# Source-chunk numbers packed eight to a word for the last layer's PE loop, with repeated PE waits thinned out

A Trainium2 kernel in raw Bass, reviewed for correctness before it was run.

## The reference

~~~python
import numpy as np
import jax
import jax.numpy as jnp
def _softmax(x, axis=-1):
    return jax.nn.softmax(x, axis=axis)
def _gelu(x):
    return jax.nn.gelu(x, approximate=True)
def _silu(x):
    return jax.nn.silu(x)
def _sigmoid(x):
    return jax.nn.sigmoid(x)
def _layernorm(x, axis=-1, eps=1e-05):
    m = jnp.mean(x, axis=axis, keepdims=True)
    v = jnp.var(x, axis=axis, keepdims=True)
    return (x - m) / jnp.sqrt(v + eps)
def _scatter_add(tgt, idx, src, axis=0):
    return tgt.at[idx].add(src)
def _segment_sum(src, seg, n):
    return jax.ops.segment_sum(src, seg, n)
kernel_name = 'mk_gnn_preln_d4_gnn_r16_73e607'
def setup_inputs(seed: int=0):
    np.random.seed(seed)
    _w = jnp.asarray
    def _rec_inputs():
        import jax
        import jax.numpy as jnp
        _gk = jax.random.key(seed)
        x = -8.776e-05 + 1 * jax.random.normal(jax.random.fold_in(_gk, 1), (625, 512), jnp.float32)
        _s = jax.random.randint(jax.random.fold_in(_gk, 2), (5000,), 0, 625, jnp.int32)
        _d = jax.random.randint(jax.random.fold_in(_gk, 3), (5000,), 0, 625, jnp.int32)
        _loop = jnp.arange(625, dtype=jnp.int32)
        src = jnp.concatenate([_s, _d, _loop])
        dst = jnp.concatenate([_d, _s, _loop])
        _o = jnp.argsort(dst, stable=True)
        src = src[_o]
        dst = dst[_o]
        edge_attr_64 = 0.000279952 + 1.00013 * jax.random.normal(jax.random.fold_in(_gk, 11), (10625, 64), jnp.float32)
        edge_type_2 = jax.random.randint(jax.random.fold_in(_gk, 14), (10625,), 0, 2, jnp.int32)
        return (x, src, dst, edge_attr_64, edge_type_2)
    x, src, dst, edge_attr_64, edge_type_2 = _rec_inputs()
    def _L0_gnn_setup():
        import jax, jax.numpy as jnp
        import numpy as np
        NUM_RELATIONS = 2
        NUM_BASES = 30
        HIDDEN = 512
        N_NODES = 625
        N_EDGES = 10000
        def rgcn_gate_layer(x, row, col, edge_type, basis, att, gate_w, root, bias):
            H = x.shape[1]
            w = jnp.einsum('rb,bio->rio', att, basis)
            x_j = x[col]
            msgs = []
            for r in range(NUM_RELATIONS):
                gate = jax.nn.sigmoid(x_j @ gate_w[r, :, 0])
                msgs.append(gate[:, None] * x_j @ w[r])
            msg = jnp.where((edge_type == 0)[:, None], msgs[0], msgs[1])
            agg = jax.ops.segment_sum(msg, row, num_segments=x.shape[0])
            return agg + x @ root + bias
        key = jax.random.key(seed)
        ks = jax.random.split(key, 16)
        H, R, B = (HIDDEN, NUM_RELATIONS, NUM_BASES)
        bound = 1.0 / np.sqrt(B * H)
        u = lambda k, shape: jax.random.uniform(k, shape, jnp.float32, -bound, bound)
        inp = {'x': jax.random.normal(ks[0], (N_NODES, H), jnp.float32), 'edge_index': jax.random.randint(ks[1], (2, N_EDGES), 0, N_NODES, jnp.int32), 'edge_type': jax.random.randint(ks[2], (N_EDGES,), 0, R, jnp.int32), 'basis1': u(ks[3], (B, H, H)), 'att1': u(ks[4], (R, B)), 'gate_w1': u(ks[5], (R, H, 1)), 'root1': u(ks[6], (H, H)), 'bias1': u(ks[7], (H,)), 'basis2': u(ks[8], (B, H, H)), 'att2': u(ks[9], (R, B)), 'gate_w2': u(ks[10], (R, H, 1)), 'root2': u(ks[11], (H, H)), 'bias2': u(ks[12], (H,))}
        return inp
    _L0_gnn_all = _L0_gnn_setup()
    _L0_gnn_in = {k: v for k, v in _L0_gnn_all.items() if k in ('basis1', 'att1', 'gate_w1', 'root1', 'bias1', 'basis2', 'att2', 'gate_w2', 'root2', 'bias2')}
    del _L0_gnn_all
    def _L1_gnn_setup():
        import jax, jax.numpy as jnp
        import numpy as np
        N_NODES = 6250
        N_EDGES = 50000
        DIM = 512
        key = jax.random.key(seed)
        k1, k2, k3, k4 = jax.random.split(key, 4)
        scale = 1.0 / np.sqrt(DIM)
        embedding = jax.random.normal(k1, (N_NODES, DIM), dtype=jnp.float32)
        edge_index = jax.random.randint(k2, (2, N_EDGES), 0, N_NODES, dtype=jnp.int64)
        W_gcn = jax.random.normal(k3, (DIM, DIM), dtype=jnp.float32) * scale
        b_gcn = jnp.zeros((DIM,), dtype=jnp.float32)
        W_dense = jax.random.normal(k4, (DIM, DIM), dtype=jnp.float32) * scale
        b_dense = jnp.zeros((DIM,), dtype=jnp.float32)
        return {'embedding': embedding, 'edge_index': edge_index, 'W_gcn': W_gcn, 'b_gcn': b_gcn, 'W_dense': W_dense, 'b_dense': b_dense}
    _L1_gnn_all = _L1_gnn_setup()
    _L1_gnn_in = {k: v for k, v in _L1_gnn_all.items() if k in ('W_gcn', 'b_gcn', 'W_dense', 'b_dense')}
    del _L1_gnn_all
    def _L2_gnn_setup():
        import jax, jax.numpy as jnp
        import numpy as np
        N_NODES = 1250
        N_EDGES = 20000
        HIDDEN = 512
        EDGE_DIM = 64
        LN_EPS = 1e-05
        def mish(x):
            return x * jnp.tanh(jax.nn.softplus(x))
        key = jax.random.key(seed)
        ks = jax.random.split(key, 8)
        s = lambda fan_in: 1.0 / np.sqrt(fan_in)
        return {'x': jax.random.normal(ks[0], (N_NODES, HIDDEN), dtype=jnp.float32), 'edge_index': jax.random.randint(ks[1], (2, N_EDGES), 0, N_NODES, dtype=jnp.int64), 'edge_attr': jax.random.normal(ks[2], (N_EDGES, EDGE_DIM), dtype=jnp.float32), 'W1': jax.random.normal(ks[3], (2 * HIDDEN + EDGE_DIM, HIDDEN), dtype=jnp.float32) * s(2 * HIDDEN + EDGE_DIM), 'b1': jnp.zeros((HIDDEN,), dtype=jnp.float32), 'W2': jax.random.normal(ks[4], (HIDDEN, HIDDEN), dtype=jnp.float32) * s(HIDDEN), 'b2': jnp.zeros((HIDDEN,), dtype=jnp.float32), 'W3': jax.random.normal(ks[5], (2 * HIDDEN, HIDDEN), dtype=jnp.float32) * s(2 * HIDDEN), 'b3': jnp.zeros((HIDDEN,), dtype=jnp.float32), 'W4': jax.random.normal(ks[6], (HIDDEN, HIDDEN), dtype=jnp.float32) * s(HIDDEN), 'b4': jnp.zeros((HIDDEN,), dtype=jnp.float32), 'gamma': jnp.ones((HIDDEN,), dtype=jnp.float32), 'beta': jnp.zeros((HIDDEN,), dtype=jnp.float32)}
    _L2_gnn_all = _L2_gnn_setup()
    _L2_gnn_in = {k: v for k, v in _L2_gnn_all.items() if k in ('W1', 'b1', 'W2', 'b2', 'W3', 'b3', 'W4', 'b4', 'gamma', 'beta')}
    del _L2_gnn_all
    def _L3_gnn_setup():
        import jax, jax.numpy as jnp
        import numpy as np
        N_NODES = 625
        N_EDGES = 10000
        D_FEAT = 512
        OUT_CH = 512
        key = jax.random.key(seed)
        k1, k2, k3, k4 = jax.random.split(key, 4)
        x = jax.random.normal(k1, (N_NODES, D_FEAT), dtype=jnp.float32)
        edge_index = jax.random.randint(k2, (N_EDGES, 2), 0, N_NODES, dtype=jnp.int64)
        W = jax.random.normal(k3, (OUT_CH, 2 * D_FEAT), dtype=jnp.float32) / np.sqrt(2 * D_FEAT)
        b = jax.random.normal(k4, (OUT_CH,), dtype=jnp.float32) * 0.01
        return {'x': x, 'edge_index': edge_index, 'num_local_nodes': N_NODES, 'W': W, 'b': b}
    _L3_gnn_all = _L3_gnn_setup()
    _L3_gnn_in = {k: v for k, v in _L3_gnn_all.items() if k in ('W', 'b')}
    del _L3_gnn_all
    return {'x': x, 'src': src, 'dst': dst, 'edge_attr_64': edge_attr_64, 'edge_type_2': edge_type_2, 'L0_gnn_basis1': _L0_gnn_in['basis1'], 'L0_gnn_att1': _L0_gnn_in['att1'], 'L0_gnn_gate_w1': _L0_gnn_in['gate_w1'], 'L0_gnn_root1': _L0_gnn_in['root1'], 'L0_gnn_bias1': _L0_gnn_in['bias1'], 'L0_gnn_basis2': _L0_gnn_in['basis2'], 'L0_gnn_att2': _L0_gnn_in['att2'], 'L0_gnn_gate_w2': _L0_gnn_in['gate_w2'], 'L0_gnn_root2': _L0_gnn_in['root2'], 'L0_gnn_bias2': _L0_gnn_in['bias2'], 'L1_gnn_W_gcn': _L1_gnn_in['W_gcn'], 'L1_gnn_b_gcn': _L1_gnn_in['b_gcn'], 'L1_gnn_W_dense': _L1_gnn_in['W_dense'], 'L1_gnn_b_dense': _L1_gnn_in['b_dense'], 'L2_gnn_W1': _L2_gnn_in['W1'], 'L2_gnn_b1': _L2_gnn_in['b1'], 'L2_gnn_W2': _L2_gnn_in['W2'], 'L2_gnn_b2': _L2_gnn_in['b2'], 'L2_gnn_W3': _L2_gnn_in['W3'], 'L2_gnn_b3': _L2_gnn_in['b3'], 'L2_gnn_W4': _L2_gnn_in['W4'], 'L2_gnn_b4': _L2_gnn_in['b4'], 'L2_gnn_gamma': _L2_gnn_in['gamma'], 'L2_gnn_beta': _L2_gnn_in['beta'], 'L3_gnn_W': _L3_gnn_in['W'], 'L3_gnn_b': _L3_gnn_in['b']}
def reference(x, src, dst, edge_attr_64, edge_type_2, L0_gnn_basis1, L0_gnn_att1, L0_gnn_gate_w1, L0_gnn_root1, L0_gnn_bias1, L0_gnn_basis2, L0_gnn_att2, L0_gnn_gate_w2, L0_gnn_root2, L0_gnn_bias2, L1_gnn_W_gcn, L1_gnn_b_gcn, L1_gnn_W_dense, L1_gnn_b_dense, L2_gnn_W1, L2_gnn_b1, L2_gnn_W2, L2_gnn_b2, L2_gnn_W3, L2_gnn_b3, L2_gnn_W4, L2_gnn_b4, L2_gnn_gamma, L2_gnn_beta, L3_gnn_W, L3_gnn_b):
    import jax
    import jax.numpy as jnp
    def _L0_gnn_ref(x, edge_index, edge_type, basis1, att1, gate_w1, root1, bias1, basis2, att2, gate_w2, root2, bias2):
        import jax, jax.numpy as jnp
        import numpy as np
        NUM_RELATIONS = 2
        NUM_BASES = 30
        HIDDEN = 512
        N_NODES = 625
        N_EDGES = 10000
        def rgcn_gate_layer(x, row, col, edge_type, basis, att, gate_w, root, bias):
            H = x.shape[1]
            w = jnp.einsum('rb,bio->rio', att, basis)
            x_j = x[col]
            msgs = []
            for r in range(NUM_RELATIONS):
                gate = jax.nn.sigmoid(x_j @ gate_w[r, :, 0])
                msgs.append(gate[:, None] * x_j @ w[r])
            msg = jnp.where((edge_type == 0)[:, None], msgs[0], msgs[1])
            agg = jax.ops.segment_sum(msg, row, num_segments=x.shape[0])
            return agg + x @ root + bias
        row, col = (edge_index[0], edge_index[1])
        h = jax.nn.relu(rgcn_gate_layer(x, row, col, edge_type, basis1, att1, gate_w1, root1, bias1))
        out = rgcn_gate_layer(h, row, col, edge_type, basis2, att2, gate_w2, root2, bias2)
        return out
    def _L1_gnn_ref(embedding, edge_index, W_gcn, b_gcn, W_dense, b_dense):
        import jax, jax.numpy as jnp
        import numpy as np
        N_NODES = 6250
        N_EDGES = 50000
        DIM = 512
        N = embedding.shape[0]
        loop = jnp.arange(N, dtype=edge_index.dtype)
        src = jnp.concatenate([edge_index[0], loop])
        dst = jnp.concatenate([edge_index[1], loop])
        deg = jax.ops.segment_sum(jnp.ones_like(dst, dtype=embedding.dtype), dst, num_segments=N)
        dinv = jnp.where(deg > 0, jax.lax.rsqrt(deg), 0.0)
        norm = dinv[src] * dinv[dst]
        h = embedding @ W_gcn
        msg = h[src] * norm[:, None]
        agg = jax.ops.segment_sum(msg, dst, num_segments=N) + b_gcn
        return agg @ W_dense + b_dense
    def _L2_gnn_ref(x, edge_index, edge_attr, W1, b1, W2, b2, W3, b3, W4, b4, gamma, beta):
        import jax, jax.numpy as jnp
        import numpy as np
        N_NODES = 1250
        N_EDGES = 20000
        HIDDEN = 512
        EDGE_DIM = 64
        LN_EPS = 1e-05
        def mish(x):
            return x * jnp.tanh(jax.nn.softplus(x))
        src, dst = (edge_index[0], edge_index[1])
        edge_feat = jnp.concatenate([x[src], x[dst], edge_attr], axis=-1)
        h = mish(edge_feat @ W1 + b1)
        messages = mish(h @ W2 + b2)
        agg = jax.ops.segment_sum(messages, dst, num_segments=x.shape[0])
        u = mish(jnp.concatenate([x, agg], axis=-1) @ W3 + b3)
        out = u @ W4 + b4
        y = x + out
        mu = jnp.mean(y, axis=-1, keepdims=True)
        var = jnp.mean(jnp.square(y - mu), axis=-1, keepdims=True)
        return (y - mu) * jax.lax.rsqrt(var + LN_EPS) * gamma + beta
    def _L3_gnn_ref(x, edge_index, num_local_nodes, W, b):
        import jax, jax.numpy as jnp
        import numpy as np
        N_NODES = 625
        N_EDGES = 10000
        D_FEAT = 512
        OUT_CH = 512
        src = edge_index[:, 0]
        tgt = edge_index[:, 1]
        x_i = x[src]
        x_j = x[tgt]
        x_ij = jnp.concatenate([x_i, x_j], axis=1)
        m_ij = jax.nn.relu(x_ij @ W.T + b)
        out = jax.ops.segment_sum(m_ij, src, num_segments=num_local_nodes)
        return out
    edge_index = jnp.stack([src, dst])
    edge_index_t = jnp.stack([src, dst], axis=1)
    h = jnp.maximum(_layernorm(x, axis=-1), 0.0)
    x = x + _L0_gnn_ref(h, edge_index, edge_type_2, L0_gnn_basis1, L0_gnn_att1, L0_gnn_gate_w1, L0_gnn_root1, L0_gnn_bias1, L0_gnn_basis2, L0_gnn_att2, L0_gnn_gate_w2, L0_gnn_root2, L0_gnn_bias2)
    h = jnp.maximum(_layernorm(x, axis=-1), 0.0)
    x = x + _L1_gnn_ref(h, edge_index, L1_gnn_W_gcn, L1_gnn_b_gcn, L1_gnn_W_dense, L1_gnn_b_dense)
    h = jnp.maximum(_layernorm(x, axis=-1), 0.0)
    x = x + _L2_gnn_ref(h, edge_index, edge_attr_64, L2_gnn_W1, L2_gnn_b1, L2_gnn_W2, L2_gnn_b2, L2_gnn_W3, L2_gnn_b3, L2_gnn_W4, L2_gnn_b4, L2_gnn_gamma, L2_gnn_beta)
    h = jnp.maximum(_layernorm(x, axis=-1), 0.0)
    x = x + _L3_gnn_ref(h, edge_index_t, 625, L3_gnn_W, L3_gnn_b)
    return x
_drawn_inputs = setup_inputs
def setup_inputs(seed=0):
    import zlib
    import numpy as np
    out = dict(_drawn_inputs(seed))
    spreads = {'L1_gnn_b_gcn': (0.0, 0.1),
     'L1_gnn_b_dense': (0.0, 0.1),
     'L2_gnn_b1': (0.0, 0.1),
     'L2_gnn_b2': (0.0, 0.1),
     'L2_gnn_b3': (0.0, 0.501),
     'L2_gnn_b4': (0.0, 0.311),
     'L2_gnn_gamma': (1.0, 0.2),
     'L2_gnn_beta': (0.0, 0.1)}
    factors = {'L0_gnn_basis1': 8.0,
     'L0_gnn_att1': 8.0,
     'L0_gnn_gate_w1': 8.0,
     'L0_gnn_root1': 8.0,
     'L0_gnn_bias1': 8.0,
     'L0_gnn_basis2': 8.0,
     'L0_gnn_att2': 8.0,
     'L0_gnn_gate_w2': 23.375,
     'L0_gnn_root2': 8.0,
     'L0_gnn_bias2': 8.0,
     'L3_gnn_b': 4.4}
    for name, (base, spread) in spreads.items():
        noise = np.random.default_rng([zlib.crc32(name.encode()), seed]).standard_normal(out[name].shape)
        drawn = base * np.exp(spread * noise) if base else spread * noise
        out[name] = jnp.asarray(drawn.astype(out[name].dtype))
    for name, factor in factors.items():
        out[name] = (out[name] * factor).astype(out[name].dtype)
    return out
~~~

## The kernel before

This version passed the check below.

Parts that the change does not touch are left out, as marked.

~~~python
import itertools
from contextlib import ExitStack
import numpy as np
import concourse.bass as bass
from concourse import mybir
F32 = mybir.dt.float32
F32R = mybir.dt.float32r
BF16 = mybir.dt.bfloat16
FP16 = mybir.dt.float16
I32 = mybir.dt.int32
ALU = mybir.AluOpType
ACT = mybir.ActivationFunctionType
AX_X = mybir.AxisListType.X
P = 128
N = 625
E = 10625
D = 512
ED = 64
NB = 30
NT = -(-N // P)
NP = NT * P
KT = D // P
ET = -(-E // P)
HALF = NP // 2
SUB = 28
PACK = 4096.0
QROWS = P
EPS = 1e-5
CLAMP = 1e9
NG = NT + 1
NS = ET + NT - 2
SC = NS + 1
REC = 4 + ED
ROUND = 12582912.0
KIND = 1024.0
LOW = 1
PART = NS // 3
assert ET == 3 * SUB and NS == 3 * PART and PART * P < PACK and (PACK + 1) * PART * P < 2**24 and NB * 4 <= QROWS
TAIL = NP - 512
SPREAD = (N - (NT - 1) * P) // 16 * 16
def gnn_stack(nc, a, out):
    ctx = ExitStack()
    with ctx:
        def sb(name, shape, dt, where=ctx):
            return where.enter_context(nc.sbuf_tensor(name, shape, dt))
        TURN = (2, 3)
        sems = {}
        def sem(name):
            if name not in sems:
                sems[name] = nc.alloc_semaphore(name)
            return sems[name]
        def end_phase(kept=()):
            nc.clear_and_free_semaphores([sems.pop(n) for n in list(sems)
                                            if n not in kept and not n.startswith("norm_")])
            nc.all_engine_barrier()
        def above_zero(v):
            return not isinstance(v, int) or v > 0
        def dram(name, shape, dt=F32):
            return nc.dram_tensor(name, shape, dt, kind="Internal").ap()
        w1_dram = dram("w1_scratch", (8, P, D))
        w2_dram = dram("w2_scratch", (8, (KT - LOW) * P // 4, D))
        tables = [[dram(f"table_{l}_{s}", (NP, D)) for s in "ij"] for l in (2, 3)]
        rec3_dram = dram("rec3_scratch", (P * SC, REC))
        rec5_dram = dram("rec5_scratch", (P * SC, 2))
        PS = ctx.enter_context(nc.psum_tensor("PS", [P, 8, 512], F32))
        x_rows = sb("x_rows", [P, NT, D], F32)
        h_rows = sb("h_rows", [P, NT, D], F32)
        hT = sb("hT", [P, KT, NP], F32)
        ident = sb("ident", [P, P], F32)
        slot_of_col = sb("slot_of_col", [P, P], F32)
        chunk_of = sb("chunk_of", [1, 2, SC], I32)
        two = sb("two", [P, 1], F32)
        stats = sb("stats", [P, NT, 6], F32)
        moments = sb("moments", [P, NT, 2], F32)
        small = sb("small", [P, 8, 2 * NT], F32)
        small2 = sb("small2", [P, 5, NT], F32)
        def newton_rsqrt(dve, name, n, v, r0, tmp, r):
            nc.vector.tensor_tensor(tmp, r0, r0, ALU.mult).then_inc(sem(name), 1)
            dve.wait_ge(sem(name), n + 1)
            nc.vector.tensor_tensor(r, tmp, v, ALU.mult).then_inc(sem(name), 1)
            dve.wait_ge(sem(name), n + 2)
            nc.vector.tensor_scalar(tmp, r, -0.5, 1.5, ALU.mult, ALU.add).then_inc(sem(name), 1)
            dve.wait_ge(sem(name), n + 3)
            nc.vector.tensor_tensor(r, r0, tmp, ALU.mult).then_inc(sem(name), 1)
            dve.wait_ge(sem(name), n + 4)
        var_eps, ln_var, rs0, rtmp, rstd = (small[:, j, 0:NT] for j in range(5))
# ... lines 87 to 134 left out
        rec5_src = sb("rec5_src", [P, ET, 2], F32)
        slot_row = sb("slot_row", [P, 2, ET], I32)
        counts_rec = sb("counts_rec", [P, 2 * NT * NP], F32)
        rec = counts_rec[:, 0:SC * REC].rearrange("p (t w) -> p t w", t=SC)
        wide = sb("wide", [P, 2 * KT * D], F32)
        w2 = wide[:, 0:KT * D].rearrange("p (k o) -> p k o", k=KT)
        early = ctx.enter_context(ExitStack())
        with early:
            RING1, RING2, COLS1, COLS2, STAGE, HOT = 4, 8, 32, 24, 6, 6
            part_of = lambda p: slice(SUB * p, SUB * (p + 1))
            pairs_of = lambda h, cols: len(range(h, cols // 2, STAGE // 2))
            counts = [counts_rec[:, NT * NP * r:NT * NP * (r + 1)].rearrange("p (c n) -> p c n", c=NT) for r in range(2)]
            w_rel = [sb("w_rel0", [P, 2, KT, D], F32, early), wide[:].rearrange("p (r k o) -> p r k o", r=2, k=KT)]
            ring1 = sb("ring1", [P, RING1, 4 * D], F32, early)
            ring2 = sb("ring2", [P, RING2, LOW * D], F32, early)
            y_more = sb("y_more", [P, 2, D], F32, early)
            stage = sb("stage", [P, STAGE, D], F32, early)
            root = sb("root", [P, KT, D], F32, early)
            rows_in = sb("rows_in", [P, 4, D], F32, early)
            packed = sb("packed", [P, NT, NP], F32, early)
            ones_part = sb("ones_part", [P, NP], F32, early)
            is_slot = sb("is_slot", [P, HOT, P], FP16, early)
            is_src = sb("is_src", [P, HOT, NP], FP16, early)
            words = sb("words", [1, SC // 8], I32, early)
            node_of_col = sb("node_of_col", [P, NP], FP16, early)
            idx = sb("idx", [P, ET, 2], I32, early)
            ends = sb("ends", [P, 2, ET], F32, early)
            kind = sb("kind", [P, ET], F32, early)
            att_col = [sb(f"att_col{l}", [QROWS, 2], F32, early) for l in range(2)]
            quarter = sb("quarter", [QROWS, 4], F32, early)
            mixer = [sb(f"mixer{l}", [QROWS, 32], F32, early) for l in range(2)]
            att2 = sb("att2", [P, 2 * NB], F32, early)
            gate_cols = sb("gate_cols", [P, KT, 4], F32, early)
            bgcn_col = sb("bgcn_col", [P, KT], F32, early)
            rec3_src = sb("rec3_src", [P, SUB, REC], F32, early)
            place = sb("place", [P, 2, ET], F32, early)
            etype = slot_row[:, 0, :]
            bgcn_rep = stage[:, 0, :].rearrange("p (k n) -> p k n", k=KT)
            shift_row = ones_part[:, 0:D]
            earlier = sb("earlier", [P, P], BF16, early)
            earlier_tile = sb("earlier_tile", [P, ET + 1], BF16, early)
            one_col = sb("one_col", [P, 1], BF16, early)
            sort_space = wide
            sort_at = list(itertools.accumulate([0, NG * P, NG * ET, NG * (ET + 1), 2 * ET, 2 * ET, 2 * ET, 2 * SC, 2 * NG, 2 * NG, 2 * NG, NG, 2 * ET, 4 * SC, SC // 8, D // 2]))
            part = lambda j: sort_space[:, sort_at[j]:sort_at[j + 1]]
            per_tile = part(0).bitcast(BF16).rearrange("p (d k q) -> p d k q", d=2, k=NG)
# ... lines 181 to 188 left out
            words_f, none = part(13), part(14).bitcast(BF16)
            blank = ring2[:].rearrange("p b o -> p (b o)")[:, 0:SC // 2 * REC]
            adj = ring1[:, 0:2, :].rearrange("p b o -> p (b o)")[:, 0:NT * NP].rearrange("p (c n) -> p c n", c=NT)
            w_gcnT, w_dense = (ring2[:, 4 * j:4 * j + 4, :] for j in range(2))
# ... lines 193 to 195 left out
            def y(r, c):
                n = 2 * c + r
                return y_more[:, n, :] if n < 2 else ring1[:, 3 - (n - 2) // 4, (n - 2) % 4 * D:((n - 2) % 4 + 1) * D]
            def y_first(r, c):
                n = 2 * c + r
                return y_more[:, n, :] if n < 2 else root[:, n - 2, :] if n < 2 + KT else ring1[:, 3, (n - 2 - KT) * D:(n - 1 - KT) * D]
            bias1, bias2, bdense_row, b1_row = (rows_in[:, j, :] for j in range(4))
            deg, ln_deg, dinv0, dtmp, dinv = (small2[:, j, :] for j in range(5))
            SIDE, SORT_BANK, MOVE_BANK = 7, 5, 6
            TAIL_OF = lambda c: (5, c * TAIL) if c < 4 else (6, 0)
            SORT_RING, SORT_W = HOT * NP // (P + 2 * SC), P + 2 * SC
            hots = is_src[:].rearrange("p b n -> p (b n)")[:, 0:SORT_RING * SORT_W].rearrange("p (b n) -> p b n", b=SORT_RING)
            tails = PS[:, 5:7, :].rearrange("p b (u o) -> p (b u) o", o=TAIL)
            NCOLS = COLS1 + COLS2
            MIX_FIRST, MIX_SORT, MIX_COUNT = 2, range(2, 80, 4), tuple(t - (t == 57) for t in (1 + 33 * k // 10 for k in range(26)))
            SORT_MIXED = MIX_FIRST + len(MIX_SORT)
            COUNT_MIXED = SORT_MIXED + len(MIX_COUNT)
# ... lines 213 to 216 left out
            LATE = (0, 0, 0, 0, 2, 2, 1, 1, 1, 1)
            late_at = [COUNT_MIXED + sum(LATE[:n]) for n in range(len(Y0) + 1)]
            LATE_MIX = {n: range(late_at[n], late_at[n + 1]) for n in range(len(Y0))}
            slot_of = [n % 4 if n < late_at[2 + KT] else (n - late_at[2 + KT]) % 3 for n in range(NCOLS)]
            times = [slot_of[:n].count(slot_of[n]) for n in range(NCOLS)]
            last_in = [max((m for m in range(n) if slot_of[m] == slot_of[n]), default=None) for n in range(NCOLS)]
            W1_BEFORE, LOW_FROM, BLANK_AFTER = 37, 40, 14
            piece = lambda n: ("mix1", n) if n < COLS1 else ("mix2", n - COLS1)
            SUM2_BEFORE_H1 = (16, 11, 11, 11, 11)
            assert late_at[-1] == NCOLS and COLS1 < W1_BEFORE and sum(SUM2_BEFORE_H1) <= 2 * NB
            side = {}
            block = early.enter_context(nc.Block())
            @block.tensor
            def _(pe):
# ... lines 231 to 281 left out
                def turn_rows(c, bank):
                    for k in range(KT):
                        m = nc.tensor.transpose(PS[:, bank, k * P:(k + 1) * P], h_rows[:, c, k * P:(k + 1) * P], ident[:])
                    m.then_inc(sem("side_mm"), 1)
                def gates(l, chunks, bank):
                    for n, c in enumerate(chunks):
                        for k in range(KT):
# ... lines 289 to 354 left out
                for n in Y0_LATE:
                    r, c = Y0[n]
                    if n == early_late + 2:
                        pe.wait_ge(sem("packed"), 3 * NT)
                    product(c, w_rel[0][:, r, :, :], solo(("Y0", r, c)) if n < early_late + 2 else turn(("Y0", r, c), alone)).then_inc(sem("side_mm"), 1)
                    for m in LATE_MIX[n]:
                        if n == early_late + 1:
# ... lines 362 to 436 left out
            def _(sp):
# ... lines 438 to 495 left out
                for h in range(STAGE // 2):
                    sp.wait_ge(sem(f"w_out{h}"), 64 * pairs_of(h, COLS1 + COLS2))
                sp.wait_ge(sem("chunk_of"), 2)
                sp.wait_ge(sem("hot_used"), ET + NS)
                for r in range(2):
# ... lines 501 to 525 left out
            def _(pool):
# ... lines 527 to 536 left out
                for h in range(2):
                    pool.dma_start(rec3_dram.rearrange("(p t) w -> p (t w)", p=P)[:, h * SC // 2 * REC:(h + 1) * SC // 2 * REC],
                                   blank).then_inc(sem("pad_out"), 16)
                pool.dma_start(rec5_dram.rearrange("(p t) w -> p (t w)", p=P), blank[:, 0:2 * SC]).then_inc(sem("pad_out"), 16)
                def slots_of_part(p):
                    pool.wait_ge(sem(f"rec3_in{p}"), 16)
# ... lines 543 to 558 left out
            def _(dve):
                def move_hots(e):
# ... lines 561 to 564 left out
                    for j, value in enumerate((values[:, 0, :], values[:, 1, :])):
                        nc.vector.tensor_scalar(hots[:, e % SORT_RING, P + SC * j:P + SC * (j + 1)], node_of_col[:, 0:SC], slot_tile[:, 1, e:e + 1],
                                                value[:, e:e + 1], ALU.is_equal, ALU.mult).then_inc(sem("one_hot"), 1)
                def read_moved():
                    moved = PS[:, MOVE_BANK, 0:2 * SC].rearrange("p (j t) -> p j t", j=2)
                    dst_s, kind_s, src_s, weight_s = (by_chunk[:, j, :] for j in range(4))
                    dve.wait_ge(sem("hot_used"), ET)
# ... lines 572 to 605 left out
                def records():
                    nc.vector.tensor_copy(rec5_src[:, :, 0].bitcast(I32), idx[:, :, 1]).then_inc(sem("rec_set"), 1)
                    nc.vector.tensor_scalar(rec5_src[:, :, 1], place[:, 0, :], 1.0, None, ALU.add).then_inc(sem("rec_set"), 1)
                    dve.wait_ge(sem("rec3_in0"), 16)
                    nc.vector.tensor_scalar(rec3_src[:, :, 2], place[:, 1, part_of(0)], 1.0, None, ALU.add).then_inc(sem("rec_set"), 1)
                def pack_chunks():
                    digit = chunk_f[:, 1, :].rearrange("p (j i) -> p j i", i=8)
                    dve.wait_ge(sem("chunk_f"), 4)
                    for i in range(7, -1, -1):
                        if i == 7:
                            nc.vector.tensor_copy(words_f, digit[:, :, i]).then_inc(sem("word_step"), 1)
                        else:
                            nc.vector.scalar_tensor_tensor(words_f, words_f, 8.0, digit[:, :, i], ALU.mult, ALU.add).then_inc(sem("word_step"), 1)
                        dve.wait_ge(sem("word_step"), 8 - i)
                    nc.vector.tensor_copy(words[:], words_f[0:1, :]).then_inc(sem("words"), 1)
                def tile_counts():
                    dve.wait_ge(sem("tile_sums"), 1)
                    nc.vector.tensor_copy(per_tile[0:ET].rearrange("t d k p -> t (d k) p"),
                                          PS[0:ET, SORT_BANK, 0:2 * NG].unsqueeze(2).broadcast_to((ET, 2 * NG, P))).then_inc(sem("per_tile"), 1)
                    dve.wait_ge(sem("first_tile"), 1)
                    nc.vector.memset(first_tile[:, :, NG - 1], float(NS)).then_inc(sem("first_tile"), 1)
                def slots(d):
                    n, k, v = tiles_of[:, d, :], slot[:, d, :], slot_tile[:, d, :]
                    rank = PS[:, SORT_BANK, 0:NG * (ET + 1)].rearrange("p (k t) -> p k t", k=NG)
                    dve.wait_ge(sem("ranked"), 2 - d)
                    step = sem(f"slot_step{d}")
                    nc.vector.tensor_scalar(n, rank[:, :, ET], 1.0 / P, (P - 1) / P - 255.0 / 512, ALU.mult, ALU.add).then_inc(step, 1)
                    dve.wait_ge(step, 1)
                    nc.vector.tensor_scalar(n, n, ROUND, -ROUND, ALU.add, ALU.add).then_inc(step, 1)
                    dve.wait_ge(step, 2)
                    for j in range(1, NT):
# ... lines 637 to 653 left out
                    nc.vector.scalar_tensor_tensor(k, v, -float(P), k, ALU.mult, ALU.add).then_inc(step, 1)
                    dve.wait_ge(step, 12)
                    nc.vector.scalar_tensor_tensor(ranks[:, 0, :], k, float(SC), v, ALU.mult, ALU.add).then_inc(step, 1)
                    dve.wait_ge(step, 13)
                    nc.vector.tensor_copy(slot_row[:, d, :], ranks[:, 0, :]).then_inc(sem(f"slot_row{d}"), 1)
                def chunks(d):
                    f = chunk_f[:, d, :]
                    for j in range(1, NT):
                        if j == 1:
                            nc.vector.tensor_scalar(f, slot_of_col[:, 0:SC], first_tile[:, d, j:j + 1], None, ALU.is_gt).then_inc(sem("chunk_f"), 1)
                        else:
                            dve.wait_ge(sem("chunk_f"), 4 * (1 - d) + j - 1)
                            nc.vector.scalar_tensor_tensor(f, slot_of_col[:, 0:SC], first_tile[:, d, j:j + 1], f,
                                                           ALU.is_gt, ALU.add).then_inc(sem("chunk_f"), 1)
                    dve.wait_ge(sem("chunk_f"), 4 * (2 - d))
                    nc.vector.tensor_copy(chunk_of[0:1, d, :], f[0:1, :]).then_inc(sem("chunk_of"), 1)
                def unpack(g, c):
                    v, n = packed[:, c, :], NT * g + c
                    w = counts[1][:, c, :] if g == 0 else ones_part[:]
                    dve.wait_ge(sem("packed"), n + 1)
                    if n > NT:
                        dve.wait_ge(sem("ones_read"), 2 * (n - NT))
                    nc.vector.tensor_scalar(w, v, 1.0 / PACK, -(PART * P / 2) / PACK, ALU.mult, ALU.add).then_inc(sem("ones_part"), 1)
                    dve.wait_ge(sem("ones_part"), 2 * n + 1)
                    nc.vector.tensor_scalar(w, w, ROUND, -ROUND, ALU.add, ALU.add).then_inc(sem("ones_part"), 1)
                    dve.wait_ge(sem("ones_part"), 2 * n + 2)
                    if g == 0:
                        nc.vector.scalar_tensor_tensor(counts[0][:, c, :], w, -PACK, v, ALU.mult, ALU.add).then_inc(sem("counts"), 1)
                    else:
                        dve.wait_ge(sem("counts"), n - NT + 1)
                        nc.vector.tensor_tensor(counts[1][:, c, :], counts[1][:, c, :], w, ALU.add).then_inc(sem("ones_read"), 1)
# ... lines 685 to 687 left out
                def sum2(n):
# ... lines 689 to 692 left out
                    if b == 0:
                        nc.vector.tensor_scalar(w, ring2[:, b % RING2, :], scale, None, ALU.mult).then_inc(sem("summed2"), 1)
                    else:
                        dve.wait_ge(sem("summed2"), n - 1)
                        nc.vector.scalar_tensor_tensor(w, ring2[:, b % RING2, :], scale, w, ALU.mult, ALU.add).then_inc(sem("summed2"), 1)
# ... lines 698 to 736 left out
                for e in range(ET):
# ... lines 738 to 745 left out
                    if e == 56:
                        chunks(1)
                    if e == 60:
                        pack_chunks()
                    if e == 76:
                        chunks(0)
                read_moved()
                for t in range(NS):
# ... lines 754 to 765 left out
                dve.wait_ge(sem("att2_in"), 16)
                dve.wait_ge(sem("chunk_of"), 2)
                dve.wait_ge(sem("rows_in"), 16)
                for c in range(NT):
# ... lines 770 to 779 left out
                for n in range(done, 2 * NB):
                    sum2(n)
                for c in range(NT):
                    gate(("G1", c), c + 2, slice(2 * c, 2 * c + 2))
                    if c == 0:
                        for m in range(NT):
                            nc.vector.tensor_tensor(x_rows[:, m, :], x_rows[:, m, :], bias2, ALU.add).then_inc(sem("xb"), 1)
                nc.vector.tensor_tensor(all_edges[:], counts[0], counts[1], ALU.add).then_inc(sem("all_edges"), 1)
                dve.wait_ge(sem("all_edges"), 1)
                nc.vector.tensor_reduce(deg, all_edges[:], AX_X, ALU.add).then_inc(sem("deg"), 1)
                dve.wait_ge(sem("bgcn_in"), 16)
                dve.wait_ge(sem("w_rel2_in"), 32)
                for k in range(KT):
                    nc.vector.tensor_scalar(bgcn_rep[:, k, :], slot_of_col[:], 0.0, bgcn_col[:, k:k + 1], ALU.mult,
                                            ALU.add).then_inc(sem("bgcn_rep"), 1)
                dve.wait_ge(sem("deg"), 1)
                nc.vector.tensor_scalar(deg, deg, 1.0, None, ALU.add).then_inc(sem("deg"), 1)
                dve.wait_ge(sem("dinv_e"), 1)
                newton_rsqrt(dve, "dinv", 0, deg, dinv0, dtmp, dinv)
                for c in range(NT):
                    dve.wait_ge(sem("o1_mm"), c + 1)
                    dve.wait_ge(sem("xb"), c + 1)
                    nc.vector.tensor_tensor(x_rows[:, c, :], x_rows[:, c, :], PS[:, c, :], ALU.add).then_inc(sem("x1"), 1)
                    dve.wait_ge(sem("x1"), c + 1)
                    norm_chunk(0, c)
                for s in range(NT):
                    dve.wait_ge(sem("side_ev"), side["adj", (NT + 1) * s // 4] + 1)
                    own = adj[:, s, s * P:(s + 1) * P]
                    nc.vector.tensor_tensor(own, own, ident[:], ALU.add).then_inc(sem("adj"), 1)
                dve.wait_ge(sem("side_ev"), side["shift"] + 1)
                nc.vector.tensor_tensor(shift_row, shift_row, bdense_row, ALU.add).then_inc(sem("shift"), 1)
# ... lines 811 to 831 left out
            def _(act):
                alone = side["Y0", *Y0[Y0_LATE[1]]] + 1
                def turned(name):
                    n = side[name]
                    act.wait_ge(sem("side_mm"), n + 1)
                    return SIDE if n < alone else 5 + n % 3
                def keep_stage(name, s):
                    bank = turned(name)
# ... lines 840 to 852 left out
                def keep_turned(name, c, relu):
                    bank = turned(name)
                    nc.scalar.activation(hT[:, :, c * P:(c + 1) * P], PS[:, bank, :].rearrange("p (k n) -> p k n", k=KT),
                                         ACT.Relu if relu else ACT.Copy).then_inc(sem("side_ev"), 1)
                def gate_exp(name, cols):
                    bank = turned(name)
                    width = cols.stop - cols.start
                    nc.scalar.activation(gate_e[:, cols], PS[:, bank, 0:width], ACT.Exp, scale=-1.0).then_inc(sem("side_ev"), 1)
                def keep_product(name, out, scale=None):
                    bank = turned(name)
                    if scale is None:
                        nc.scalar.copy(out, PS[:, bank, :]).then_inc(sem("side_ev"), 1)
                    else:
                        nc.scalar.mul(out, PS[:, bank, :], scale).then_inc(sem("side_ev"), 1)
                def norm_chunk(q, c):
# ... lines 868 to 957 left out
        FIRST = 3 * P
        U_OF = [(k, cols) for cols in (slice(0, FIRST), slice(FIRST, NP)) for k in range(KT)]
        U_BANK = (7, 6, 5, 0, 1, 2, 3, 4)
        U_AHEAD = 2
# ... lines 962 to 968 left out
        with p3:
# ... lines 970 to 988 left out
            N_TURN = SC // TURN_GROUP
            TURNS_ACT, TURNS_AHEAD = 10, 16
            TURNS_AFTER = {-1: range(16, 19), 0: range(19, N_TURN)}
# ... lines 992 to 1147 left out
            def _(pe):
                def pre(t):
                    pe.wait_ge(sem(f"pair3_{t % GOT3}"), 16 * (t // GOT3) + 16)
                    if t % TURN_GROUP == 0:
                        attr_kept(t // TURN_GROUP)
                    if t == 2:
                        pe.wait_ge(sem("mish0"), 1)
# ... lines 1155 to 1163 left out
                def bias(t):
                    pe.wait_ge(sem("mish0"), t + 1)
                    nc.tensor.matmul(PS[:, mes_bank(t), :], ones[:], b2_rows[:], start=True, stop=False, skip_group_check=True)
                def message(t):
                    chunk = None
                    bias(t)
                    o = PS[:, mes_bank(t), :]
                    for k in range(KT):
                        m = nc.tensor.matmul(o, hidT[:, t % 2, k * P:(k + 1) * P], w2[:, k, :], start=False,
                                             stop=(k == KT - 1), skip_group_check=True)
                        if k == 1 and t:
                            chunk = chunk_at(t - 1)
                    m.then_inc(sem("mes_mm"), 1)
                    return chunk
                def chunk_at(t):
                    return pe.value_load(chunk_of[0:1, 1, t:t + 1], min_val=0, max_val=NT - 1)
                def seg_sum(t, c):
                    pe.wait_ge(sem("is_dst3"), t + 1)
                    pe.wait_ge(sem("mes_hi"), t + 1)
                    pe.wait_ge(sem("mes_lo"), t + 1)
                    for part in (mes_hi, mes_lo):
                        m = nc.tensor.matmul(PS[:, bass.ds(c, 1), :].rearrange("p c o -> p (c o)"), is_dst3[:, t % HOT3, :], part[:, t % 2, :],
                                             start=False, stop=False, skip_group_check=True)
                    m.then_inc(sem("sum_mm3"), 1)
                def attr_kept(j):
                    if j < TURNS_ACT:
                        pe.wait_ge(sem("attr_T"), j + 1)
                    else:
                        pe.wait_ge(sem("attr_late"), j - TURNS_ACT + 1)
                def attr_words(t):
                    return counts_rec[:, t * REC + 4:t * REC + 4 + P]
                def turn(j):
                    if j >= NT:
                        attr_kept(j - NT)
                    for g in range(TURN_GROUP):
                        m = nc.tensor.transpose(PS[:, j % NT, g * P:(g + 1) * P],
                                                attr_words(TURN_GROUP * j + g), ident[:])
                    m.then_inc(sem("attr_tp"), 1)
                def clear():
# ... lines 1203 to 1212 left out
                for s in range(-1, NS + 2):
# ... lines 1214 to 1218 left out
                    if 0 <= s - 1 < NS:
                        chunk = message(s - 1)
                    if 0 <= s + 1 < NS:
                        pre(s + 1)
# ... lines 1223 to 1230 left out
                    if 0 <= s - 2 < NS:
                        seg_sum(s - 2, chunk if s - 1 < NS else chunk_at(s - 2))
        end_phase(("w4_in", "rows2_in", "b3_in"))
        own_hi = sb("own_hi", [P, NT, D], F32R)
        own_lo = sb("own_lo", [P, NT, D], F32R)
        p45 = ExitStack()
        with p45:
            GOT5, HOT5, PAIR5, SPLIT5, TURN_GROUP = 8, 16, 6, 3, 4
            LAG5 = 3
            in_two = lambda t: t % 2 == 1
# ... lines 1241 to 1244 left out
            got5 = u_space[:, 0:GOT5 * D].rearrange("p (b o) -> p b o", b=GOT5)
            rec5 = wide[:, PAIR5 * D:PAIR5 * D + 2 * SC].rearrange("p (t w) -> p t w", t=SC)
            none5 = sb("none5", [P, D], BF16, p45)
            pair5 = wide[:, 0:PAIR5 * D].rearrange("p (b o) -> p b o", b=PAIR5)
# ... lines 1249 to 1254 left out
            N_TURN = SC // TURN_GROUP
            TURN_BANK, OWN_BANKS = 5, (6, 7)
            Y_BANK, T4_BANK, TABLE_BANK, SELF_BANK = (5, 6, 7, 0, 1), (2, 3), (4, 5), (6, 7)
            NU = len(U_OF)
# ... lines 1259 to 1284 left out
            def _(dve):
# ... lines 1286 to 1343 left out
                def add_pair(t):
                    dve.wait_ge(sem(f"got5_{t % GOT5}"), 16 * (t // GOT5) + 16)
                    dve.wait_ge(sem("own_mm"), t + 1)
                    if t >= PAIR5:
                        dve.wait_ge(sem("relu5"), t - PAIR5 + 1)
                        if in_two(t - PAIR5):
                            dve.wait_ge(sem("sum_lo"), (t - PAIR5) // 2 + 1)
# ... lines 1351 to 1384 left out
                def low_sum(t):
                    n = t // 2
                    dve.wait_ge(sem("relu5"), t + 1)
                    if n >= SPLIT5:
                        dve.wait_ge(sem("sum_mm5"), t - 2 * SPLIT5 + 1)
# ... lines 1390 to 1402 left out
            def _(act):
# ... lines 1404 to 1426 left out
                def turned(j):
                    act.wait_ge(sem("turned"), j + 1)
                    if j >= 2:
                        act.wait_ge(sem("own_mm"), TURN_GROUP * (j - 1))
                    nc.scalar.copy(is_srcT[:, j % 2, :, :].rearrange("p g e -> p (g e)"), PS[:, TURN_BANK, :]).then_inc(sem("is_srcT"), 1)
                for c in range(NT):
                    act.wait_ge(sem("agh_tp"), c + 1)
# ... lines 1434 to 1450 left out
                for t in range(NS):
                    if t % TURN_GROUP == 1 and t // TURN_GROUP + 1 < N_TURN:
                        turned(t // TURN_GROUP + 1)
                    act.wait_ge(sem("pair_sum5"), t + 1)
                    if t >= PAIR5:
                        act.wait_ge(sem("sum_mm5"), t - PAIR5 + 1)
                    if in_two(t):
                        if t // 2 >= SPLIT5:
                            act.wait_ge(sem("sum_mm5"), t - 2 * SPLIT5 + 1)
                            act.wait_ge(sem("sum_lo"), t // 2 - SPLIT5 + 1)
                        nc.scalar.activation(sum_hi[:, t // 2 % SPLIT5, :], pair5[:, t % PAIR5, :], ACT.Relu).then_inc(sem("relu5"), 1)
                    else:
                        nc.scalar.activation(relu5[:, t // 2 % (PAIR5 // 2), :], pair5[:, t % PAIR5, :], ACT.Relu).then_inc(sem("relu5"), 1)
            @block.tensor
            def _(pe):
# ... lines 1466 to 1469 left out
                def y_rows(c):
                    pe.wait_ge(sem("u_mish"), KT if c < FIRST // P else NU)
                    for k in range(KT):
                        m = nc.tensor.matmul(PS[:, Y_BANK[c], :], xu[:, k, c * P:(c + 1) * P], w4[:, k, :],
# ... lines 1474 to 1491 left out
                    pe.wait_ge(sem("y_ev"), 3)
                    if c >= 2:
                        pe.wait_ge(sem("t40_ev"), c - 1)
                    for k in range(KT):
                        m = nc.tensor.matmul(PS[:, SELF_BANK[c % 2], :], hT[:, k, c * P:(c + 1) * P], l3w[:, k, :],
                                             start=(k == 0), stop=(k == KT - 1))
                    m.then_inc(sem("t40_mm"), 1)
                def turn(j):
                    pe.wait_ge(sem("is_src5"), TURN_GROUP * (j + 1))
                    if j:
                        pe.wait_ge(sem("is_srcT"), j)
                    for g in range(TURN_GROUP):
                        m = nc.tensor.transpose(PS[:, TURN_BANK, g * P:(g + 1) * P], is_src5[:, (TURN_GROUP * j + g) % HOT5, :].bitcast(F32), ident[:])
                    m.then_inc(sem("turned"), 1)
                def own(t, chunk):
                    pe.wait_ge(sem("is_srcT"), t // TURN_GROUP + 1)
                    if t >= 2:
                        pe.wait_ge(sem("pair_sum5"), t - 1)
                    l = is_srcT[:, t // TURN_GROUP % 2, t % TURN_GROUP, :]
                    for n, part in enumerate((own_hi, own_lo)):
                        m = nc.tensor.matmul(PS[:, OWN_BANKS[t % 2], :], l, part[:, bass.ds(chunk, 1), :].rearrange("p c o -> p (c o)"),
                                             start=(n == 0), stop=(n == 1))
                    m.then_inc(sem("own_mm"), 1)
                def seg_sum(t, chunk):
                    pe.wait_ge(sem("relu5"), t + 1)
                    at = PS[:, bass.ds(chunk, 1), :].rearrange("p c o -> p (c o)")
                    if in_two(t):
                        pe.wait_ge(sem("sum_lo"), t // 2 + 1)
                        for part in (sum_hi, sum_lo):
                            m = nc.tensor.matmul(at, is_src5[:, t % HOT5, :], part[:, t // 2 % SPLIT5, :], start=False, stop=False, skip_group_check=True)
                    else:
                        m = nc.tensor.matmul(at, is_src5[:, t % HOT5, :].bitcast(F32), relu5[:, t // 2 % (PAIR5 // 2), :],
                                             start=False, stop=False, skip_group_check=True)
                    m.then_inc(sem("sum_mm5"), 1)
                for n in range(U_AHEAD, KT - 1):
                    u_half(n, 0, hT)
                for c in range(NT):
                    pe.wait_ge(sem("agg3"), c + 1)
                    turn_rows("agh", agg_rows, c, c)
                pe.wait_ge(sem("agh_tc"), 1)
                u_half(KT - 1, 0, hT)
                pe.wait_ge(sem("agh_tc"), NT)
                for n in range(KT):
                    u_half(n, 1, aggT).then_inc(sem("u_mm"), 1)
                for n in range(KT, NU):
                    u_half(n, 0, hT)
                    u_half(n, 1, aggT).then_inc(sem("u_mm"), 1)
# ... lines 1539 to 1551 left out
                turn4(NT - 1)
                table_of(NT - 1)
                for c in range(NT - 3, NT):
                    self_of(c)
                pe.wait_ge(sem("none5"), 1)
                pe.wait_ge(sem("t41_ev"), NT)
                turn(0)
                for c in range(NT):
                    nc.tensor.matmul(PS[:, c, :], none5[:, 0:P], none5[:], start=True, stop=False, skip_group_check=True)
                pe.wait_ge(sem("t40_ev"), NT)
                chunks = {}
                for s in range(NS + LAG5):
                    if s % TURN_GROUP == 1 and s // TURN_GROUP + 1 < N_TURN:
                        turn(s // TURN_GROUP + 1)
                    if s < NS:
                        chunks[s] = pe.value_load(chunk_of[0:1, 0, s:s + 1], min_val=0, max_val=NT - 1)
                        own(s, chunks[s])
                    if 0 <= s - LAG5:
                        seg_sum(s - LAG5, chunks.pop(s - LAG5))
def by_rows(basis):
    b, i, o = basis.shape
    rows = np.zeros((i // 16, QROWS, 4 * o), basis.dtype)
    rows[:, :4 * b] = basis.reshape(b, 4, 4, i // 16, o).transpose(3, 0, 1, 2, 4).reshape(i // 16, 4 * b, 4 * o)
    return rows
def pad_rows(v):
    return np.concatenate([v, np.zeros((QROWS - len(v),) + v.shape[1:], v.dtype)])
def lay_out(inputs):
    g = {n: np.asarray(v) for n, v in inputs.items()}
    f32 = np.float32
    ends = np.full((ET * P, 2), NP, np.int32)
    ends[:E, 0], ends[:E, 1] = g["src"], g["dst"]
# ... lines 1583 to 1589 left out
    arrays = {
# ... lines 1591 to 1599 left out
        "in_quarter": pad_rows(np.tile(np.eye(4, dtype=f32), (NB, 1))),
# ... lines 1601 to 1615 left out
    for n in ("L0_gnn_root1", "L0_gnn_root2", "L1_gnn_W_dense",
              "L2_gnn_W1", "L2_gnn_W2", "L2_gnn_W3", "L2_gnn_W4"):
        arrays[n] = g[n]
    return arrays
def kernel(**inputs):
    import concourse.bacc as bacc
# ... lines 1622 to 1624 left out
    args = {n: nc.dram_tensor(n, v.shape, mybir.dt.from_np(v.dtype), kind="ExternalInput").ap()
            for n, v in arrays.items()}
    out = nc.dram_tensor("out", (N, D), F32, kind="ExternalOutput").ap()
    gnn_stack(nc, args, out)
    r = run_bass_kernel_spmd(nc, [arrays], core_ids=[0])
    return r.results[0]["out"]
~~~

## The change

The last layer's PE loop loaded one chunk number per slot tile from SBUF into a register. The change packs eight base-8 digits into one integer on VectorE late in the first phase, so that PE loads one word per eight tiles and extracts each chunk with a shift and a mask. The destination chunks keep their plain one-number-per-tile table, now two-dimensional. PE also drops waits that an earlier wait or another engine's wait already implies: `is_srcT` is awaited once per group of four, and `relu5` only on the tiles that do not go through the high/low split.

~~~diff
--- before.py
+++ after.py
@@ -67,9 +67,10 @@
         h_rows = sb("h_rows", [P, NT, D], F32)
         hT = sb("hT", [P, KT, NP], F32)
         ident = sb("ident", [P, P], F32)
         slot_of_col = sb("slot_of_col", [P, P], F32)
-        chunk_of = sb("chunk_of", [1, 2, SC], I32)
+        chunk_of = sb("chunk_of", [1, SC], I32)
+        src_words = sb("src_words", [1, SC // 8], I32)
         two = sb("two", [P, 1], F32)
         stats = sb("stats", [P, NT, 6], F32)
         moments = sb("moments", [P, NT, 2], F32)
         small = sb("small", [P, 8, 2 * NT], F32)
@@ -155,8 +156,10 @@
             ones_part = sb("ones_part", [P, NP], F32, early)
             is_slot = sb("is_slot", [P, HOT, P], FP16, early)
             is_src = sb("is_src", [P, HOT, NP], FP16, early)
             words = sb("words", [1, SC // 8], I32, early)
+            src_chunks = sb("src_chunks", [1, SC], F32, early)
+            src_words_f = sb("src_words_f", [1, SC // 8], F32, early)
             node_of_col = sb("node_of_col", [P, NP], FP16, early)
             idx = sb("idx", [P, ET, 2], I32, early)
             ends = sb("ends", [P, 2, ET], F32, early)
             kind = sb("kind", [P, ET], F32, early)
@@ -617,8 +620,17 @@
                         else:
                             nc.vector.scalar_tensor_tensor(words_f, words_f, 8.0, digit[:, :, i], ALU.mult, ALU.add).then_inc(sem("word_step"), 1)
                         dve.wait_ge(sem("word_step"), 8 - i)
                     nc.vector.tensor_copy(words[:], words_f[0:1, :]).then_inc(sem("words"), 1)
+                def pack_src_chunks():
+                    digit = src_chunks[:].rearrange("p (j i) -> p j i", i=8)
+                    for i in range(7, -1, -1):
+                        if i == 7:
+                            nc.vector.tensor_copy(src_words_f[:], digit[:, :, i]).then_inc(sem("src_word_step"), 1)
+                        else:
+                            nc.vector.scalar_tensor_tensor(src_words_f[:], src_words_f[:], 8.0, digit[:, :, i], ALU.mult, ALU.add).then_inc(sem("src_word_step"), 1)
+                        dve.wait_ge(sem("src_word_step"), 8 - i)
+                    nc.vector.tensor_copy(src_words[:], src_words_f[:]).then_inc(sem("src_words"), 1)
                 def tile_counts():
                     dve.wait_ge(sem("tile_sums"), 1)
                     nc.vector.tensor_copy(per_tile[0:ET].rearrange("t d k p -> t (d k) p"),
                                           PS[0:ET, SORT_BANK, 0:2 * NG].unsqueeze(2).broadcast_to((ET, 2 * NG, P))).then_inc(sem("per_tile"), 1)
@@ -665,9 +677,9 @@
                             dve.wait_ge(sem("chunk_f"), 4 * (1 - d) + j - 1)
                             nc.vector.scalar_tensor_tensor(f, slot_of_col[:, 0:SC], first_tile[:, d, j:j + 1], f,
                                                            ALU.is_gt, ALU.add).then_inc(sem("chunk_f"), 1)
                     dve.wait_ge(sem("chunk_f"), 4 * (2 - d))
-                    nc.vector.tensor_copy(chunk_of[0:1, d, :], f[0:1, :]).then_inc(sem("chunk_of"), 1)
+                    nc.vector.tensor_copy(chunk_of[:] if d else src_chunks[:], f[0:1, :]).then_inc(sem("chunk_of"), 1)
                 def unpack(g, c):
                     v, n = packed[:, c, :], NT * g + c
                     w = counts[1][:, c, :] if g == 0 else ones_part[:]
                     dve.wait_ge(sem("packed"), n + 1)
@@ -791,8 +803,9 @@
                 dve.wait_ge(sem("w_rel2_in"), 32)
                 for k in range(KT):
                     nc.vector.tensor_scalar(bgcn_rep[:, k, :], slot_of_col[:], 0.0, bgcn_col[:, k:k + 1], ALU.mult,
                                             ALU.add).then_inc(sem("bgcn_rep"), 1)
+                pack_src_chunks()
                 dve.wait_ge(sem("deg"), 1)
                 nc.vector.tensor_scalar(deg, deg, 1.0, None, ALU.add).then_inc(sem("deg"), 1)
                 dve.wait_ge(sem("dinv_e"), 1)
                 newton_rsqrt(dve, "dinv", 0, deg, dinv0, dtmp, dinv)
@@ -1175,9 +1188,9 @@
                             chunk = chunk_at(t - 1)
                     m.then_inc(sem("mes_mm"), 1)
                     return chunk
                 def chunk_at(t):
-                    return pe.value_load(chunk_of[0:1, 1, t:t + 1], min_val=0, max_val=NT - 1)
+                    return pe.value_load(chunk_of[0:1, t:t + 1], min_val=0, max_val=NT - 1)
                 def seg_sum(t, c):
                     pe.wait_ge(sem("is_dst3"), t + 1)
                     pe.wait_ge(sem("mes_hi"), t + 1)
                     pe.wait_ge(sem("mes_lo"), t + 1)
@@ -1503,24 +1516,25 @@
                     for g in range(TURN_GROUP):
                         m = nc.tensor.transpose(PS[:, TURN_BANK, g * P:(g + 1) * P], is_src5[:, (TURN_GROUP * j + g) % HOT5, :].bitcast(F32), ident[:])
                     m.then_inc(sem("turned"), 1)
                 def own(t, chunk):
-                    pe.wait_ge(sem("is_srcT"), t // TURN_GROUP + 1)
+                    if t % TURN_GROUP == 0:
+                        pe.wait_ge(sem("is_srcT"), t // TURN_GROUP + 1)
                     if t >= 2:
                         pe.wait_ge(sem("pair_sum5"), t - 1)
                     l = is_srcT[:, t // TURN_GROUP % 2, t % TURN_GROUP, :]
                     for n, part in enumerate((own_hi, own_lo)):
                         m = nc.tensor.matmul(PS[:, OWN_BANKS[t % 2], :], l, part[:, bass.ds(chunk, 1), :].rearrange("p c o -> p (c o)"),
                                              start=(n == 0), stop=(n == 1))
                     m.then_inc(sem("own_mm"), 1)
                 def seg_sum(t, chunk):
-                    pe.wait_ge(sem("relu5"), t + 1)
                     at = PS[:, bass.ds(chunk, 1), :].rearrange("p c o -> p (c o)")
                     if in_two(t):
                         pe.wait_ge(sem("sum_lo"), t // 2 + 1)
                         for part in (sum_hi, sum_lo):
                             m = nc.tensor.matmul(at, is_src5[:, t % HOT5, :], part[:, t // 2 % SPLIT5, :], start=False, stop=False, skip_group_check=True)
                     else:
+                        pe.wait_ge(sem("relu5"), t + 1)
                         m = nc.tensor.matmul(at, is_src5[:, t % HOT5, :].bitcast(F32), relu5[:, t // 2 % (PAIR5 // 2), :],
                                              start=False, stop=False, skip_group_check=True)
                     m.then_inc(sem("sum_mm5"), 1)
                 for n in range(U_AHEAD, KT - 1):
@@ -1563,9 +1577,12 @@
                 for s in range(NS + LAG5):
                     if s % TURN_GROUP == 1 and s // TURN_GROUP + 1 < N_TURN:
                         turn(s // TURN_GROUP + 1)
                     if s < NS:
-                        chunks[s] = pe.value_load(chunk_of[0:1, 0, s:s + 1], min_val=0, max_val=NT - 1)
+                        if s % 8 == 0:
+                            word = pe.value_load(src_words[0:1, s // 8:s // 8 + 1], min_val=0, max_val=8**8 - 1)
+                        chunks[s] = nc.s_assert_within((word >> 3 * (s % 8)) & 7, 0, NT - 1,
+                                                       skip_runtime_bounds_check_because="a chunk number is a sum of four comparisons")
                         own(s, chunks[s])
                     if 0 <= s - LAG5:
                         seg_sum(s - LAG5, chunks.pop(s - LAG5))
 def by_rows(basis):
~~~

## The check

The check is the build for the chip, then a run in the instruction-level simulator with its race detector on. The run must end, and the outputs must be finite and agree with the reference within bounds. The ways it can end:

A. it passes
B. a data race: two accesses to the same memory (SBUF, PSUM or DRAM) that nothing orders, a PSUM bank conflict among them
C. a semaphore race: a wait that different increments can meet, or an increment or clear that is not ordered with a wait and can change what the wait sees
D. deadlock or hang: instructions wait on each other for ever, whether the build finds the cycle, the simulator stops, or the run times out
E. NaN or inf turns up in an output or on the way
F. wrong values: finite, but they differ from the reference by more than the check allows
G. a read of memory that was never written or still holds another tile's data, or an access out of bounds
H. the build refuses the kernel: no space, an operand or instruction that the hardware rules do not allow, or a check of the builder such as low-precision accumulation
I. the chip stops the program with an error

## The review, before the run

The constants are NT = 5, ET = 84, NS = 87, SC = 88, so SC // 8 = 11 words, and N_TURN = 22.

**Removed `relu5` wait (odd tiles).** PE reads `sum_hi`, which ACT writes with `.then_inc(sem("relu5"), 1)`, and `sum_lo`, which DVE writes. PE now waits only on `sem("sum_lo")` at t // 2 + 1. `low_sum(t)` begins with `dve.wait_ge(sem("relu5"), t + 1)`, so the chain is ACT write, `relu5`, DVE, `sum_lo`, PE. The edge is transitive but complete. Even tiles still wait on `relu5`. Reuse of `sum_hi` is still guarded by ACT's wait on `sum_mm5`, which is unchanged.

**Thinned `is_srcT` wait.** For the four tiles of a group the old wait value was the same, t // 4 + 1. `own` runs in order on PE, and t % 4 == 0 comes first, so the other three inherit it. ACT's overwrite two groups later waits on `own_mm`, which still counts once per tile.

**`src_chunks`.** `chunks(0)` writes it at e == 76 and raises `chunk_of` to 2, since `chunks(1)` at e == 56 gave 1. DVE passes `dve.wait_ge(sem("chunk_of"), 2)` well before `pack_src_chunks()`. SP's wait at 2 still covers the read of `chunk_f` in `wide`. The copy to a separate tensor is needed because `wide` is refilled later, and it is in place.

**Packing chain.** i runs 7 to 0. Each step increments `src_word_step`, and the wait is 8 - i, giving 1 to 8. Every in-place step is therefore ordered on its predecessor, and the final copy comes after 8. The Horner order puts digit i at bit 3·i, matching `(word >> 3 * (s % 8)) & 7` with s = 8j + i. Digits are at most 4, so a word is at most 4·(8^8 − 1)/7, about 9.6 million. That is below 2^24, exact in fp32, and within `max_val=8**8 - 1`. The last tile, s = 86, uses word 10 of 11. All 88 digits are written, so nothing unwritten is read.

**`src_words` across phases.** DVE writes it in the first phase and PE reads it in the third. No engine waits on `sem("src_words")`. The order rests on the end of the first block and on `nc.all_engine_barrier()` in `end_phase`. The semaphore's clear also comes after the block's end. The old `chunk_of` table crossed phases through the same barriers, but its writes were also awaited inside the phase. This is the ordering that deserves the least trust, though an engine drain at the barrier closes it. `src_words` is allocated in the outer context, so it survives `early`.

**Register lifetime.** With LAG5 = 3, a chunk from one word is used after the next word is loaded. Each `value_load` must keep its own register. The old loop already held several loaded values across the same lag. At most two words are now live, plus a few derived values.

**Shapes.** `chunk_of[:]` and `src_chunks[:]` are both [1, 88], matching `f[0:1, :]`. `chunk_at` was updated to two indices. All new operands start at partition 0.

**SBUF space.** The first phase is the one that grows. The visible tensors add up to about 211.6 KB of about 212,800 bytes (about 208 KiB), before padding and whatever the omitted lines allocate. The change takes 352 bytes from `chunk_of` and adds 44 + 352 + 44, a net of 88 bytes, or about 128 with 32-byte padding. That probably fits but cannot be closed from the shown code. Later phases shrink.

**Deadlock.** Only waits were removed on PE, and the new DVE waits depend on DVE alone. Two more semaphores are allocated in the first phase.

**Builder.** `s_assert_within` with a skip reason on a shift-and-mask expression is accepted if the existing packed `words` table is read the same way. Its base-8 layout suggests that it is.

Chances: A 84%, B 4%, C 2%, D 1%, E 0.5%, F 2%, G 1%, H 5%, I 0.5%.
Forecast: A.

## The result

The version passed the check. It also gave the right result on a Trainium2 chip.

## Which parts matter

Each of these was run through the same check:

- the change without its part at lines 669 to 795 (from `nc.vector.tensor_copy(chunk_of[0:1, d, :], f[0:1, :]).then_inc(sem("ch`) of the kernel before: was refused by the build ("IndexError: too many indices for AP: access pattern is 2-dimensional, but 3 were indexed /   line 1644, in kernel: gnn_stack(nc, args, out) /   line 561, in gnn_stack: @block.vector")
- the change without its part at lines 1507 to 1516 (from `pe.wait_ge(sem("is_srcT"), t // TURN_GROUP + 1)`) of the kernel before: passed the check

## Why

**The thinned `relu5` wait.** On odd tiles PE reads `sum_hi`, which ACT writes with `.then_inc(sem("relu5"), 1)`, and `sum_lo`, which DVE writes. PE now waits only with `pe.wait_ge(sem("sum_lo"), t // 2 + 1)`. In code order `low_sum(t)` on DVE starts with `dve.wait_ge(sem("relu5"), t + 1)`, so `sum_lo` cannot reach that count before ACT has written that tile's `sum_hi`. Even tiles have no DVE step between ACT and PE. Dropping the wait from the `else` branch too would have left PE's read of `relu5[...]` with no shown wait to order it (not run).

**The thinned `is_srcT` wait.** For tiles 4g to 4g+3 the old wait value was g+1 each time. `own` is traced in rising t on one engine, so the wait at `t % TURN_GROUP == 0` covers the other three. The last group starts at t = 84 and waits for 22, which is N_TURN. Reuse of the two-deep `is_srcT` ring is guarded on ACT by `act.wait_ge(sem("own_mm"), TURN_GROUP * (j - 1))`, which the change leaves alone. The run that kept the old waits also passed, so the packing does not depend on the thinning; no run shows the thinning without the packing.

**The packing arithmetic.** `chunks(0)` sums four comparisons, so each digit is 0 to 4. The loop `for i in range(7, -1, -1)` puts digit i at bit 3·i, and PE reads `(word >> 3 * (s % 8)) & 7`. The largest word is 4·(8^8 − 1)/7 = 9,586,980, under 2^24, hence exact in fp32 and under `max_val=8**8 - 1`. Running i upwards, with the first copy and the step waits changed to match, would have reversed the digits, and base 16 would have needed up to 31 bits and lost low digits to rounding (neither run). No runtime bounds check covers the result because of `skip_runtime_bounds_check_because`, so this arithmetic alone keeps the `bass.ds(chunk, 1)` slices inside five chunks.

**Ordering inside the packing.** `pack_src_chunks()` has no wait for `src_chunks`, but DVE earlier passes `dve.wait_ge(sem("chunk_of"), 2)`, and `chunks(0)` and `chunks(1)` each give one increment. Each step increments `src_word_step` and then waits for 8 − i, that is 1 to 8. A missing step wait would have left a same-engine read after write, which the Trainium skill's page "VectorE: DVE Perf Modes" says the pipeline flush does not make safe (not run).

**`src_words` over phases.** No shown line waits on `sem("src_words")`. DVE writes the words in the first phase and PE loads them in the last, with at least the `nc.all_engine_barrier()` of the shown `end_phase` call between. The race detector accepted this.

**Indices.** `chunk_of` became two-dimensional, so every user had to change together. With the old three-index copy left in `chunks` and the packing call dropped, the build stopped: "IndexError: too many indices for AP: access pattern is 2-dimensional, but 3 were indexed". That run says nothing about the packing itself, because it ended at tracing.

**Space.** The shown first-phase tensors come to about 211.6 KB, and the change adds a net 88 bytes before padding. The build accepted it; the remaining margin is not shown.

No completed run drops a wait that the change keeps or alters the digit layout, so the account of those places rests on the code and the pass. No timing is shown.

## On a chip

The version gave the right result on a Trainium2 chip, by the stated result. A simulator pass alone would leave open whether real timing respects an order that rests on a transitive wait or on a phase barrier; a correct result on a chip agrees with the order read from the code but does not cover every timing. This rests on the code and the stated result.

## The review in hindsight

The review forecast A, and that is the result. The deciding step was following the removed wait to another engine: "`low_sum(t)` begins with `dve.wait_ge(sem("relu5"), t + 1)`, so the chain is ACT write, `relu5`, DVE, `sum_lo`, PE." The count of 9.6 million against 2^24 and the match of Horner order to shift closed the wrong-values suspicion.

One step is thinner than it sounds. On `src_words` the review writes that "an engine drain at the barrier closes it". The shown `end_phase` contains a semaphore clear and `nc.all_engine_barrier()`, and no shown line states a drain. The pass supports the conclusion, not that mechanism.

It left two doubts open and said so: SBUF space and the builder's acceptance of the `s_assert_within` expression. The build settled both in favour of the kernel.

## What to carry to other kernels

When a wait is removed, find what now stands for it and check that it covers the removed event, as does, for example, an earlier wait of the same engine for the same value, or a wait whose producer itself waited for the removed event at the same trip. When numbers are packed through fp32 arithmetic, compute the largest packed word against 2^24 and match digit order to the shift, above all where the runtime bounds check is skipped. When a table loses a dimension, check every indexing of it, since one stale index stopped the build here.
